# A change to a kernel

A Trainium2 kernel in raw Bass. Each change is traced through the code before it is run; then its result is given, and at the end why.

## The inputs

From the reference program:

~~~python
kernel_name = 'mk_prb_d1_jaxref_r8_15db8b'
_drawn_inputs = setup_inputs
def setup_inputs(seed: int=0):
    np.random.seed(seed)
    _w = jnp.asarray
    def _L0_attn_setup():
        import jax, jax.numpy as jnp
        import numpy as np
        B, S, D, H = (4, 256, 128, 16)
        DK = D // H
        def apply_rope(x, pos, inv_freq):
            sincos = pos[:, :, None].astype(jnp.float32) * inv_freq
            sin = jnp.repeat(jnp.sin(sincos), 2, axis=-1)[:, None]
            cos = jnp.repeat(jnp.cos(sincos), 2, axis=-1)[:, None]
            x_rot = jnp.stack([-x[..., 1::2], x[..., ::2]], axis=-1).reshape(x.shape)
            return x * cos + x_rot * sin
        key = jax.random.key(seed)
        ks = jax.random.split(key, 5)
        scale = 1.0 / np.sqrt(D)
        x = jax.random.normal(ks[0], (B, S, D), dtype=jnp.float32)
        W_q = jax.random.normal(ks[1], (D, D), dtype=jnp.float32) * scale
        W_k = jax.random.normal(ks[2], (D, D), dtype=jnp.float32) * scale
        W_v = jax.random.normal(ks[3], (D, D), dtype=jnp.float32) * scale
        W_o = jax.random.normal(ks[4], (D, D), dtype=jnp.float32) * scale
        return {'x': x, 'W_q': W_q, 'W_k': W_k, 'W_v': W_v, 'W_o': W_o}
    _L0_attn_in = _L0_attn_setup()
    def _L0_ffn_setup():
        import jax, jax.numpy as jnp
        import numpy as np
        E, K, D, F = (8, 2, 128, 512)
        EPS = 1e-06
        B, S = (2, 128)
        key = jax.random.key(seed)
        ks = jax.random.split(key, 6)
        s_in = 1.0 / np.sqrt(D)
        s_mid = 1.0 / np.sqrt(F)
        return {'x': jax.random.normal(ks[0], (B, S, D), dtype=jnp.float32), 'Wg': jax.random.normal(ks[1], (D, E), dtype=jnp.float32) * s_in, 'gamma': jnp.ones((E, D), dtype=jnp.float32), 'beta': jnp.zeros((E, D), dtype=jnp.float32), 'W1': jax.random.normal(ks[2], (E, D, F), dtype=jnp.float32) * s_in, 'b1': jnp.zeros((E, F), dtype=jnp.float32), 'W2': jax.random.normal(ks[3], (E, F, D), dtype=jnp.float32) * s_mid, 'b2': jnp.zeros((E, D), dtype=jnp.float32)}
    _L0_ffn_in = _L0_ffn_setup()
    _d = {'L0_attn_x': _L0_attn_in['x'], 'L0_attn_W_q': _L0_attn_in['W_q'], 'L0_attn_W_k': _L0_attn_in['W_k'], 'L0_attn_W_v': _L0_attn_in['W_v'], 'L0_attn_W_o': _L0_attn_in['W_o'], 'L0_ffn_Wg': _L0_ffn_in['Wg'], 'L0_ffn_gamma': _L0_ffn_in['gamma'], 'L0_ffn_beta': _L0_ffn_in['beta'], 'L0_ffn_W1': _L0_ffn_in['W1'], 'L0_ffn_b1': _L0_ffn_in['b1'], 'L0_ffn_W2': _L0_ffn_in['W2'], 'L0_ffn_b2': _L0_ffn_in['b2']}
    _x0 = _d['L0_attn_x']
    _d['L0_attn_x'] = jax.random.normal(jax.random.fold_in(jax.random.key(seed), 1), (4, 1024, 128), dtype=_x0.dtype)
    del _x0
    return _d
def setup_inputs(seed=0):
    import zlib
    import numpy as np
    out = dict(_drawn_inputs(seed))
    spreads = {'L0_ffn_gamma': (1.0, 0.2),
     'L0_ffn_beta': (0.0, 0.316),
     'L0_ffn_b1': (0.0, 0.319),
     'L0_ffn_b2': (0.0, 0.1)}
    factors = {}
    for name, (base, spread) in spreads.items():
        noise = np.random.default_rng([zlib.crc32(name.encode()), seed]).standard_normal(out[name].shape)
        drawn = base * np.exp(spread * noise) if base else spread * noise
        out[name] = jnp.asarray(drawn.astype(out[name].dtype))
    for name, factor in factors.items():
        out[name] = (out[name] * factor).astype(out[name].dtype)
    return out
~~~

## The kernel

This version passes the check below. Parts that the changes do not touch are left out, as marked.

~~~python
import math
from contextlib import ExitStack
import numpy as np
import concourse.bass as bass
from concourse import mybir
F32 = mybir.dt.float32
F32R = mybir.dt.float32r
BF16 = mybir.dt.bfloat16
I32 = mybir.dt.int32
U32 = mybir.dt.uint32
ALU = mybir.AluOpType
ACT = mybir.ActivationFunctionType
AX = mybir.AxisListType
P = 128
B, S, D = 4, 1024, 128
H, DK = 16, 8
E, F = 8, 512
T = B * S // P
TB = S // P
CH = 512
KB = S // P
FC = F // P
VW = DK + 1
QUADS = H // 4 * B
PER_QUAD = 2 * KB
PER_BATCH = 4 * PER_QUAD
STEPS = B * PER_BATCH
UNITS = 4
COPIES = 4
HIGH_BITS = -4096
ROPE_ORDER = ((0, 0), (0, 1), (1, 1), (1, 0))
SLOT_TILES = 72
TILE_BUFFERS = 4
SCATTER_LAG = TILE_BUFFERS + 2
NAME_FROM = 5
FIRST_ROW = 2 * TB * NAME_FROM
GROUP = 8
GROUPS = 2 * T // GROUP
W_LEN = F + F + FC + 2 + D
W2_AT, B1_AT, GA_AT, BE_AT, B2_AT = F, 2 * F, 2 * F + FC, 2 * F + FC + 1, 2 * F + FC + 2
LATE_E = 4
SCALE = 1.0 / math.sqrt(DK)
SAFE = 60.0
SWAPPED = [i ^ 1 for i in range(32)]
WO_AT, COLUMNS_AT = 3, 5
TURN_AT = {6: (1, 0), 7: (1, 1), 9: (2, 0), 11: (2, 1), 13: (3, 0), 15: (3, 1)}
VALUES_AT = {7 + k: (1 + k // 4, k % 4) for k in range(4 * (B - 1))}
TOP_AT = {4: 0, 11: 1, 15: 2, 19: 3}
XH_AT = 18
ROUTE_AT, RANKS_AT, PLACE_AT, SLOTS_AT = 20, 21, 23, 24
MARK_AT = {27 + 2 * g: g for g in range(GROUPS)}
INVERT_AT = {30 + 2 * g: g for g in range(GROUPS)}
TOKENS_AT = 46
PLAIN_AT = {46 + 2 * r: (1, r) for r in range(4)}
PLAIN_AT.update({PER_BATCH * b + 37 + 4 * r: (b + 1, r) for b in range(1, B - 1) for r in range(4)})
SPLIT_AT = {n + 1: piece for n, piece in PLAIN_AT.items()}
SQUARE_AT = {n + 3: piece for n, piece in PLAIN_AT.items()}
PROJECT_AT = {PER_BATCH * (b + 1) + 3 + 2 * h: (b, h) for b in range(B - 1) for h in range(2)}
PROJECT_AT[STEPS - 4] = (B - 1, 0)
FFN_FROM, DENSE_TILES = 54, 0
FREE_STEPS = [n for n in range(FFN_FROM, STEPS) if n not in PLAIN_AT and n not in PROJECT_AT]
FIRST, SECOND, WEIGHTS_AT = {}, {}, {}
used = 0
for t in range(SLOT_TILES):
    FIRST[FREE_STEPS[used]] = t
    used += t < SLOT_TILES - DENSE_TILES
    SECOND[FREE_STEPS[used]] = t - 1
    WEIGHTS_AT[FREE_STEPS[used]] = t + 2
    used += 1
SECOND[FREE_STEPS[used]] = SLOT_TILES - 1
SECOND = {n: t for n, t in SECOND.items() if t >= 0}
WEIGHTS_AT = {n: t for n, t in WEIGHTS_AT.items() if t < SLOT_TILES}
LEAVES_BANK = [n for n in SECOND if n not in FIRST and n % KB]
NORM_AT = {min(n for n in LEAVES_BANK if n >= max(m for m in SQUARE_AT if SQUARE_AT[m][0] == b) + 1): b
           for b in range(1, B)}
FLAG_AT = {min(m for m in LEAVES_BANK if m >= n + 2): b for n, b in NORM_AT.items()}
BRANCH_AT = 61
LOAD_AT = max(SECOND) + 2
MERGE_AT = {LOAD_AT + 8 + 5 * b: b for b in range(B)}
def bank_uses():
    count, use = [0, 0], {}
    def take(k, *piece):
        count[k] += 1
        use[piece] = count[k]
    take(0, "turn", 0, 0)
    take(1, "turn", 0, 1)
    take(0, "norm", 0)
    take(0, "bound", 0)
    for n in range(STEPS):
        if n == WO_AT:
            take(0, "wo")
        if n == COLUMNS_AT:
            take(1, "rows")
        if n in TURN_AT:
            take(0, "turn", *TURN_AT[n])
        if n in VALUES_AT:
            take(1, "values", *VALUES_AT[n])
        if n == RANKS_AT:
            take(1, "ranks")
        if n == min(INVERT_AT):
            take(1, "tokens")
        if n in PLAIN_AT:
            take(0, "plain", *PLAIN_AT[n])
        if n in NORM_AT:
            take(0, "norm", NORM_AT[n])
        if n in FLAG_AT:
            take(0, "bound", FLAG_AT[n])
        if n in PROJECT_AT:
            take(0, "out", *PROJECT_AT[n])
        if n == FFN_FROM - 1:
            take(1, "tile", 0)
        if n in FIRST:
            if FIRST[n] + 1 < SLOT_TILES:
                take(1, "tile", FIRST[n] + 1)
            take(0, "one", FIRST[n])
        if n in SECOND:
            take(1, "two", SECOND[n])
    take(0, "out", B - 1, 1)
    return use
USE = bank_uses()
def build(nc, x_d, wq_d, wk_d, wv_d, wo_d, wg_d, gamma_d, beta_d, w1_d, b1_d, w2_d, b2_d, cos_d, sin_d, const_d,
          out_d):
    ctx = ExitStack()
    with ctx:
        def sb(name, shape, dt=F32):
            return ctx.enter_context(nc.sbuf_tensor(name, shape, dt))
        def sem(name):
            return ctx.enter_context(nc.semaphore(name))
        xh_d = nc.dram_tensor("normed", [T * P, D], F32, kind="Internal").ap()
        y_d = nc.dram_tensor("token_out", [FIRST_ROW + 2 * T * P, D], F32, kind="Internal").ap()
        x = sb("x", [P, T, D])
        xn = sb("xn", [P, T, D])
        xnT = sb("xnT", [P, T * P])
        v9 = sb("v9", [P, B, KB, H, VW])
        ring = sb("ring", [P, UNITS, 2, CH])
        hl = sb("hl", [P, 2, 2, S])
        stack = [[sb(f"{s}{k}", [P, S]) for s in ("qs", "ks")] for k in range(2)]
        w_all = sb("w_all", [P, E, W_LEN])
# ... lines 139 to 142 left out
        place_mark = [marks[:, k * GROUP * P:(k + 1) * GROUP * P].rearrange("p (i c) -> p i c", i=GROUP)
                      for k in range(2)]
        tile_mark = marks[:, 2 * GROUP * P:2 * GROUP * P + GROUP * SLOT_TILES].rearrange("p (i c) -> p i c", i=GROUP)
        named_at = 3 * GROUP * P
        named = [marks[:, named_at + k * 2 * GROUP * SLOT_TILES:named_at + (k + 1) * 2 * GROUP * SLOT_TILES]
                 .rearrange("p (i v c) -> p i v c", i=GROUP, v=2) for k in range(2)]
        w_tile = [xn_flat[:, k * W_LEN:(k + 1) * W_LEN] for k in range(3)]
        work = sb("work", [P, 18 * P])
        xt = [work[:, k * P:(k + 1) * P] for k in range(TILE_BUFFERS)]
        ys = [work[:, (TILE_BUFFERS + k) * P:(TILE_BUFFERS + k + 1) * P] for k in range(TILE_BUFFERS)]
        xsT = [work[:, k * P:(k + 1) * P] for k in (8, 9)]
        hT = [work[:, (10 + FC * k) * P:(10 + FC * (k + 1)) * P].rearrange("p (c n) -> p c n", c=FC) for k in range(2)]
        cnt = work[:, 0:4 * T * E].rearrange("p (a t e) -> p a t e", a=4, e=E)
        pick = work[:, 4 * T * E:6 * T * E].rearrange("p (a t e) -> p a t e", a=2, e=E)
# ... lines 157 to 161 left out
        ident, before = const[:, 0:P], const[:, P:2 * P]
# ... lines 163 to 204 left out
        flag_f = sb("flag_f", [1, B + 1])
# ... lines 206 to 209 left out
        sc = [ctx.enter_context(nc.psum_tensor(f"sc{k}", [P, 2 * CH], F32)) for k in range(2)]
        acc = [ctx.enter_context(nc.psum_tensor(f"acc{k}", [P, CH], F32)) for k in range(2)]
        bank = [ctx.enter_context(nc.psum_tensor(f"bank{k}", [P, CH], F32)) for k in range(2)]
# ... lines 213 to 223 left out
        bank_full = [sem(f"bank_full{k}") for k in range(2)]
        bank_taken = [sem(f"bank_taken{k}") for k in range(2)]
# ... lines 226 to 232 left out
        base_ok, w_ok, merged, out_ok = (sem(n) for n in ("base_ok", "w_ok", "merged", "out_ok"))
        y_home = [sem(f"y_home{b}") for b in range(B)]
        xt_in = [sem(f"xt_in{k}") for k in range(TILE_BUFFERS)]
        y_out = [sem(f"y_out{k}") for k in range(TILE_BUFFERS)]
# ... lines 237 to 239 left out
        def wait(eng, s, value):
            if value > 0:
                eng.wait_ge(s, value)
        def body_steps(b):
            return range(PER_BATCH * b - 1, PER_BATCH * (b + 1) - 1)
        @block.sync
        def _(sp):
# ... lines 247 to 253 left out
            def load_stack(q, cols, landed):
                g = q % 4
                for s in range(2):
                    for c in range(COPIES):
                        part = c // 2 if s == 0 else c % 2
                        sp.dma_start(stack[q % 2][s][c:P:COPIES, cols], hl[32 * g:32 * g + 32, s, part, cols]
                                     ).then_inc(landed, 16)
            sp.wait_ge(low_ok, 2)
            load_stack(0, slice(0, CH), first_in)
            sp.wait_ge(low_ok, 4)
            load_stack(0, slice(CH, S), stack_in[0])
            load_stack(1, slice(0, S), stack_in[1])
            sp.dma_start(rows[0:32, :], b1_d.rearrange("e (c p) -> (e c) p", p=P)).then_inc(rows_in, 16)
            sp.dma_start(rows[32:40, :], gamma_d).then_inc(rows_in, 16)
            sp.dma_start(rows[40:48, :], beta_d).then_inc(rows_in, 16)
            for e in range(E):
                sp.dma_start(w_all[:, e, 0:F], w1_d[e]).then_inc(exp_in, 16)
                sp.dma_start(w_all[:, e, W2_AT:W2_AT + F].rearrange("p (c d) -> p c d", c=FC),
                             w2_d[e].rearrange("(c p) d -> p c d", p=P)).then_inc(exp_in, 16)
                sp.dma_start(w_all[:, e, B2_AT:B2_AT + D], b2_d[e:e + 1, :].to_broadcast([P, D])).then_inc(exp_in, 16)
            def load_outputs():
                sp.wait_ge(w_ok, SLOT_TILES)
                for k in range(TILE_BUFFERS):
                    sp.wait_ge(y_out[k], 16 * SLOT_TILES // TILE_BUFFERS)
                for b in range(B):
                    at = FIRST_ROW + 2 * S * b
                    sp.dma_start(y_in[b], y_d[at:at + 2 * S, :].rearrange("(p c) d -> p (c d)", p=P)
                                 ).then_inc(y_home[b], 16)
            def store_max(q):
                b = q // 4
                sp.wait_ge(m_split[b], q % 4 + 1)
                for j in range(4):
                    for i in range(2):
                        sp.dma_start(shift[32 * j + i:32 * j + i + 1, :].rearrange("o (q c) -> o q c", c=P),
                                     mrow[TB * j:TB * (j + 1), 1 + i, :]).then_inc(m_in[b], 16)
            for b in range(B):
                sp.wait_ge(flag_ok, b + 1)
                fast = sp.value_load(flag[0:1, b:b + 1], min_val=0, max_val=1)
                for n in body_steps(b):
                    q, step = (n + 1) // PER_QUAD, (n + 1) % PER_QUAD
                    if step == 0:
                        with sp.If(fast == 0):
                            store_max(q)
                    if step == (2 if (q + 1) % 4 else 8) and 1 <= q < QUADS - 1:
                        sp.wait_ge(low_ok, 4 * ((q + 1) // 4 + 1))
                        sp.wait_ge(s_mm, 2 * PER_QUAD * q)
                        load_stack(q + 1, slice(0, S), stack_in[(q + 1) % 2])
                    if n == XH_AT:
                        for later in range(B):
                            sp.wait_ge(xh_ok, TB * (later + 1))
                            sp.dma_start(xh_d[S * later:S * (later + 1), :].rearrange("(t p) d -> p t d", p=P),
                                         xn[:, TB * later:TB * (later + 1), :]).then_inc(xh_out, 16)
                    if n == LOAD_AT:
                        load_outputs()
            for b in range(B):
                sp.wait_ge(merged, b + 1)
                for h in range(2):
                    t = TB * b + 4 * h
                    sp.wait_ge(bank_taken[0], USE["out", b, h])
                    sp.dma_start(out_d[b].rearrange("(p t) d -> p t d", t=TB)[:, 4 * h:4 * h + 4, :],
                                 x[:, t:t + 4, :]).then_inc(out_ok, 16)
            sp.wait_ge(out_ok, 16 * 2 * B)
        @block.gpsimd
        def _(pool):
# ... lines 318 to 333 left out
            for t in range(T):
                if t % 4 == 0:
                    b, h = t // TB, t // 4 % 2
                    pool.wait_ge(bank_taken[1 if t == 4 else 0], USE["turn", b, h])
                nc.gpsimd.tensor_scalar(xn[:, t, :], xn[:, t, :], small[:, 7, t:t + 1], None, ALU.mult
                                        ).then_inc(xh_ok, 1)
# ... lines 340 to 343 left out
            for t in range(SLOT_TILES + SCATTER_LAG):
                if t < SLOT_TILES:
                    if t >= TILE_BUFFERS:
                        pool.wait_ge(bank_taken[1], USE["tile", t - TILE_BUFFERS])
                    pool.indirect_dma_start(out=xt[t % TILE_BUFFERS], out_offset=None, in_=xh_d[:, :],
                                            in_offset=bass.IndirectOffsetOnAxis(ap=token[:, 0, t:t + 1], axis=0)
                                            ).then_inc(xt_in[t % TILE_BUFFERS], 16)
                if TILE_BUFFERS <= t < TILE_BUFFERS + T // 4:
                    for base in range(4 * (t - TILE_BUFFERS), 4 * (t - TILE_BUFFERS) + 4):
                        nc.gpsimd.tensor_scalar(x[:, base, :], x[:, base, :], small[:, 13, base:base + 1],
                                                small[:, 14, base:base + 1], ALU.mult, ALU.add).then_inc(base_ok, 1)
                if t >= SCATTER_LAG:
                    done = t - SCATTER_LAG
                    pool.wait_ge(bank_taken[1], USE["two", done])
                    pool.indirect_dma_start(out=y_d[:, :], in_=ys[done % TILE_BUFFERS], in_offset=None,
                                            out_offset=bass.IndirectOffsetOnAxis(ap=token[:, 1, done:done + 1], axis=0)
                                            ).then_inc(y_out[done % TILE_BUFFERS], 16)
        @block.tensor
        def _(pe):
            def enter_bank(k, *piece):
                wait(pe, bank_taken[k], USE[piece] - 1)
            pe.wait_ge(const_in, 16)
            pe.wait_ge(wqk_in, 32)
# ... lines 367 to 371 left out
            def turn(b, h):
                if b == 0:
                    pe.wait_ge((xn_dve, xn_act)[h], 4)
                else:
                    pe.wait_ge(xn_pool, TB * (b - 1) + 4 * (h + 1))
                k = h if b == 0 else 0
                enter_bank(k, "turn", b, h)
                for u in range(4):
                    last = nc.tensor.transpose(bank[k][:, u * P:(u + 1) * P], xn[:, TB * b + 4 * h + u, :], ident)
                last.then_inc(bank_full[k], 1)
            def xnT_is_there(b, h):
                pe.wait_ge(bank_taken[1 if (b, h) == (0, 1) else 0], USE["turn", b, h])
            def values_of(dst, b, m):
                for u in range(2):
                    t = TB * b + 2 * m + u
                    last = nc.tensor.matmul(dst[:, u * (D + E):(u + 1) * (D + E)], xnT[:, t * P:(t + 1) * P],
                                            wvg[:, :], start=True, stop=True)
                return last
            def values(b, m):
                xnT_is_there(b, m // 2)
                enter_bank(1, "values", b, m)
                values_of(bank[1], b, m).then_inc(bank_full[1], 1)
            def project_qk(dst, b, c, k):
                return nc.tensor.matmul(dst, wT[:, k, :], xnT[:, b * S + c * CH:b * S + (c + 1) * CH], start=True,
                                        stop=True)
            def plain(b, r):
                c, s = ROPE_ORDER[r]
                enter_bank(0, "plain", b, r)
                project_qk(bank[0][:, :], b, c, 2 * s).then_inc(bank_full[0], 1)
            def head_norms(b):
                enter_bank(0, "norm", b)
                pe.wait_ge(sq_ok, 4 * b + 4)
                for r in range(4):
                    c, s = ROPE_ORDER[r]
                    j = 32 * (2 * s + c)
                    last = nc.tensor.matmul(bank[0][j:j + 32, :], head_of[:, :], square[b][r], start=True, stop=True)
                last.then_inc(bank_full[0], 1)
            def check_bound(b):
                enter_bank(0, "bound", b)
                nc.tensor.transpose(bank[0][0:1, 0:P], norms[:, :], ident).then_inc(bank_full[0], 1)
            turn(0, 0)
            turn(0, 1)
# ... lines 414 to 464 left out
            def weigh(n):
                qh, kb = n // KB, n % KB
                b, g = qh // 8, qh // 2 % 4
                if kb == 0:
                    wait(pe, acc_out, qh - 1)
                pe.wait_ge(e_ok, 2 * n + 2)
                for j in range(4):
                    last = nc.tensor.matmul(acc[qh % 2][32 * j:32 * j + VW, :], v9[:, b, kb, 4 * g + j, :],
                                            ring[:, (2 * n + j // 2) % UNITS, j % 2, :],
                                            start=(kb == 0), stop=(kb == KB - 1))
                last.then_inc(pv_mm, 1)
            def turn_wo():
                pe.wait_ge(wo_sorted, 1)
                enter_bank(0, "wo")
                nc.tensor.transpose(bank[0][:, 0:D], wo_by_head[:, :], ident).then_inc(bank_full[0], 1)
            def turn_rows():
                pe.wait_ge(rows_in, 48)
                enter_bank(1, "rows")
                nc.tensor.transpose(bank[1][:, 0:48], rows[0:48, :], ident[0:48, 0:48]).then_inc(bank_full[1], 1)
            def ranks():
                pe.wait_ge(pick_ok, 1)
                enter_bank(1, "ranks")
                nc.tensor.matmul(bank[1][:, 0:T * E], before, cnt[:, 0, :, :], start=True, stop=True)
                nc.tensor.matmul(bank[1][:, T * E:2 * T * E], ones[:, :], cnt[:, 0, :, :], start=True, stop=True
                                 ).then_inc(bank_full[1], 1)
            def invert(g):
                pe.wait_ge(mark_ok, g + 1)
                if g == 0:
                    enter_bank(1, "tokens")
                for i in range(GROUP):
                    last = nc.tensor.matmul(bank[1][:, 0:2 * SLOT_TILES], place_mark[g % 2][:, i, :],
                                            named[g % 2][:, i, :, :].rearrange("p v c -> p (v c)"),
                                            start=(g == 0 and i == 0), stop=(g == GROUPS - 1 and i == GROUP - 1))
                last.then_inc(mark_mm if g < GROUPS - 1 else bank_full[1], 1)
            def tile_in(t):
                pe.wait_ge(xt_in[t % TILE_BUFFERS], 16 * (t // TILE_BUFFERS + 1))
                enter_bank(1, "tile", t)
                nc.tensor.transpose(bank[1][:, 0:P], xt[t % TILE_BUFFERS], ident).then_inc(bank_full[1], 1)
            def layer_one(t):
                pe.wait_ge(w_ok, t + 1)
                pe.wait_ge(bank_taken[1], USE["tile", t])
                enter_bank(0, "one", t)
                for c in range(FC):
                    last = nc.tensor.matmul(bank[0][:, c * P:(c + 1) * P], w_tile[t % 3][:, c * P:(c + 1) * P],
                                            xsT[t % 2], start=True, stop=True)
                last.then_inc(bank_full[0], 1)
            def layer_two(t):
                pe.wait_ge(bank_taken[0], USE["one", t])
                enter_bank(1, "two", t)
                for c in range(FC):
                    last = nc.tensor.matmul(bank[1][:, 0:D], hT[t % 2][:, c, :],
                                            w_tile[t % 3][:, W2_AT + c * D:W2_AT + (c + 1) * D],
                                            start=(c == 0), stop=(c == FC - 1))
                last.then_inc(bank_full[1], 1)
            def project_out(b, h):
                pe.wait_ge(oT_ok, 2 * b + h + 1)
                enter_bank(0, "out", b, h)
                for i in range(4):
                    last = nc.tensor.matmul(bank[0][:, i * D:(i + 1) * D],
                                            oT[:, h * CH + i * P:h * CH + (i + 1) * P], woT[:, :], start=True,
                                            stop=True)
                last.then_inc(bank_full[0], 1)
            def aside(n):
                if n == WO_AT:
                    turn_wo()
                if n == COLUMNS_AT:
                    turn_rows()
                if n in TURN_AT:
                    turn(*TURN_AT[n])
                if n in VALUES_AT:
                    values(*VALUES_AT[n])
                if n == RANKS_AT:
                    ranks()
                if n in INVERT_AT:
                    invert(INVERT_AT[n])
                if n in PLAIN_AT:
                    plain(*PLAIN_AT[n])
                if n in PROJECT_AT:
                    project_out(*PROJECT_AT[n])
                if n == FFN_FROM - 1:
                    tile_in(0)
                if n in FIRST:
                    if FIRST[n] + 1 < SLOT_TILES:
                        tile_in(FIRST[n] + 1)
                    layer_one(FIRST[n])
                if n in SECOND:
                    layer_two(SECOND[n])
                if n in NORM_AT:
                    head_norms(NORM_AT[n])
                if n in FLAG_AT:
                    check_bound(FLAG_AT[n])
            def attend(b, slow):
                following = None
                for n in body_steps(b):
                    q = (n + 1) // PER_QUAD
                    if n + 1 == 0:
                        pe.wait_ge(first_in, 16 * 2 * COPIES)
                        if slow:
                            pe.wait_ge(stack_in[0], 16 * 2 * COPIES)
                    elif n + 1 == 4:
                        pe.wait_ge(stack_in[0], 16 * 2 * COPIES)
                    elif (n + 1) % PER_QUAD == 0:
                        pe.wait_ge(stack_in[q % 2], 16 * 2 * COPIES * (q // 2 + 1))
                    if slow and (n + 1) % PER_QUAD == 0:
                        maxima(q)
                    for u in range(2):
                        wait(pe, e_ok, 2 * n + u + 1)
                        scores(n + 1, u, slow)
# ... lines 573 to 576 left out
                    if n >= 0:
                        if n % PER_BATCH == 0 and n > 0:
                            pe.wait_ge(v_ok, 4 * (n // PER_BATCH))
                        weigh(n)
                        aside(n)
                    if not slow and n == PER_BATCH * b + BRANCH_AT and b + 1 < B:
                        following = flag_of(b + 1)
                return following
            def flag_of(b):
                pe.wait_ge(flag_ok, b + 1)
                return pe.value_load(flag[0:1, b:b + 1], min_val=0, max_val=1)
            def batches(b, fast):
                with pe.If(fast == 1):
                    following = attend(b, False)
                    if b + 1 < B:
                        batches(b + 1, following)
                with pe.Else():
                    for later in range(b, B):
                        attend(later, True)
# ... lines 596 to 599 left out
        def _(act):
# ... lines 601 to 609 left out
            for s in range(2):
                nc.scalar.copy(wT[:, 2 * s, :], ps[:, s, :]).then_inc(wT_ok, 1)
                two = ps[:, s, :].rearrange("p (i r) -> p i r", r=2)
                rot = wT[:, 2 * s + 1, :].rearrange("p (i r) -> p i r", r=2)
                nc.scalar.copy(rot[:, :, 0], two[:, :, 1]).then_inc(wT_ok, 1)
                nc.scalar.copy(rot[:, :, 1], two[:, :, 0]).then_inc(wT_ok, 1)
            act.wait_ge(wv_tr, 1)
            nc.scalar.copy(wvg[:, 0:D], acc[1][:, 0:D]).then_inc(wvg_ok, 1)
            act.wait_ge(ln_ok, 1)
            for t in range(4, TB):
                nc.scalar.activation(xn[:, t, :], x[:, t, :], ACT.Identity, scale=small[:, 6, t:t + 1],
                                     bias=small[:, 8, t:t + 1]).then_inc(xn_act, 1)
            act.wait_ge(bank_full[1], USE["turn", 0, 1])
            nc.scalar.copy(xnT[:, CH:2 * CH], bank[1][:, :]).then_inc(bank_taken[1], 1)
            for r in range(4):
                act.wait_ge(proj, r + 1)
# ... lines 626 to 633 left out
            for n in range(STEPS):
                for u in range(2):
                    act.wait_ge(s_mm, 2 * n + u + 1)
                    nc.scalar.activation(ring[:, (2 * n + u) % UNITS, :, :],
                                         sc[u][:, :].rearrange("p (h c) -> p h c", h=2),
                                         ACT.Exp, scale=SCALE).then_inc(e_ok, 1)
                if n in SQUARE_AT:
                    b, r = SQUARE_AT[n]
# ... lines 642 to 647 left out
        def _(v):
            chain = [0]
            def link(ins):
                chain[0] += 1
                ins.then_inc(dve, 1)
                v.wait_ge(dve, chain[0])
            def bank_is_full(k, *piece):
                v.wait_ge(bank_full[k], USE[piece])
            nc.vector.memset(ones[:, :], 1.0).then_inc(ones_ok, 1)
            v.wait_ge(const_in, 16)
            nc.vector.tensor_copy(head_of[:, :], head_row).then_inc(head_ok, 1)
            def rsqrt(src, dst, ts, done=None):
# ... lines 660 to 665 left out
                for k in range(3):
# ... lines 667 to 669 left out
                    if k == 2 and done is not None:
                        last.then_inc(done, 1)
                    else:
                        link(last)
            def moments(b):
                v.wait_ge(x_in[b], 16)
                for t in range(TB * b, TB * (b + 1)):
                    last = nc.vector.bn_stats(stats[:, t, :], x[:, t, :])
                link(last)
                for t in range(TB * b, TB * (b + 1)):
                    last = nc.vector.bn_aggr(mv[:, t, :], stats[:, t, :])
                link(last)
            def factors(ts):
                link(nc.vector.tensor_scalar(small[:, 9, ts], mv[:, ts, 1], 1e-5, None, ALU.add))
                rsqrt(9, 6, ts)
                nc.vector.scalar_tensor_tensor(out=small[:, 8, ts], in0=mv[:, ts, 0], scalar=-1.0,
                                               in1=small[:, 6, ts], op0=ALU.mult, op1=ALU.mult).then_inc(ln_ok, 1)
            def split_high(r):
                c, s = ROPE_ORDER[r]
                at = slice(c * CH, (c + 1) * CH)
                return nc.vector.tensor_scalar(hl[:, s, 0, at].bitcast(I32), turned[r % 2][:, :].bitcast(I32),
                                               HIGH_BITS, None, ALU.bitwise_and)
            def bound(b):
                bank_is_full(0, "norm", b)
                nc.vector.reduce_max(norms[:, :], bank[0][:, :], AX.X).then_inc(bank_taken[0], 1)
            def decide(b):
                bank_is_full(0, "bound", b)
                of_rows = bank[0][0:1, 0:P].rearrange("o (s c h) -> o s c h", s=2, c=2)
                for k in range(2):
                    last = nc.vector.reduce_max(norm_b[:, k, :], of_rows[:, k, :, 0:H].rearrange("o c h -> o h c"), AX.X)
                last.then_inc(bank_taken[0], 1)
                v.wait_ge(bank_taken[0], USE["bound", b])
                link(nc.vector.tensor_tensor(norm_b[:, 2, :], norm_b[:, 0, :], norm_b[:, 1, :], ALU.mult))
                link(nc.vector.reduce_max(flag_f[:, B:B + 1], norm_b[:, 2, :], AX.X))
                if b == 0:
                    link(nc.vector.tensor_scalar(flag_f[:, 0:1], flag_f[:, B:B + 1], (SAFE / SCALE) ** 2, None,
                                                 ALU.is_le))
                else:
                    link(nc.vector.scalar_tensor_tensor(out=flag_f[:, b:b + 1], in0=flag_f[:, B:B + 1],
                                                        scalar=(0.0 if b == 1 else (SAFE / SCALE) ** 2), in1=flag_f[:, b - 1:b],
                                                        op0=ALU.is_le, op1=ALU.mult))
                nc.vector.tensor_copy(flag[:, b:b + 1], flag_f[:, b:b + 1]).then_inc(flag_ok, 1)
            moments(0)
            factors(slice(0, TB))
            v.wait_ge(ln_ok, 1)
            for t in range(4):
                nc.vector.tensor_scalar(xn[:, t, :], x[:, t, :], small[:, 6, t:t + 1], small[:, 8, t:t + 1],
                                        ALU.mult, ALU.add).then_inc(xn_dve, 1)
            bank_is_full(0, "turn", 0, 0)
            nc.vector.tensor_copy(xnT[:, 0:CH], bank[0][:, :]).then_inc(bank_taken[0], 1)
            v.wait_ge(rope_in, 32)
            for r in range(4):
                c, s = ROPE_ORDER[r]
                at = slice(c * CH, (c + 1) * CH)
                v.wait_ge(proj, r + 1)
                wait(v, low_ok, r - 1)
                nc.vector.tensor_tensor(rotated[:, :], sc[r % 2][:, CH:2 * CH], sin[:, at], ALU.mult)
                v.wait_ge(sq_ok, r + 1)
                nc.vector.tensor_tensor(turned[r % 2][:, :], sc[r % 2][:, 0:CH], cos[:, at], ALU.mult
                                        ).then_inc(rope_out, 1)
                v.wait_ge(rope_out, r + 1)
# ... lines 731 to 762 left out
            def tail(qh):
                g, half = qh // 2 % 4, qh % 2
                v.wait_ge(pv_mm, KB * (qh + 1))
                nc.vector.transpose(blocks[:, :, :].rearrange("p q r -> p (q r)"), acc[qh % 2][:, :]
                                    ).then_inc(acc_out, 1)
                v.wait_ge(acc_out, qh + 1)
                link(nc.vector.reciprocal(rec[:, :], blocks[:, :, DK]))
                link(nc.vector.tensor_tensor(att[:, half, :, DK * g:DK * (g + 1)], blocks[:, :, 0:DK],
                                             rec[:, :].unsqueeze(2).to_broadcast([P, H, DK]), ALU.mult))
                if g == 3:
                    nc.vector.transpose(oT[:, half * CH:(half + 1) * CH],
                                        att[:, half, :, :].rearrange("p q r -> p (q r)")).then_inc(oT_ok, 1)
            def take_wo():
                bank_is_full(0, "wo")
                nc.vector.tensor_copy(woT[:, :], bank[0][:, 0:D]).then_inc(bank_taken[0], 1)
            def take_rows():
                bank_is_full(1, "rows")
                nc.vector.tensor_copy(w_all[:, :, B1_AT:B1_AT + FC],
                                      bank[1][:, 0:32].rearrange("p (e c) -> p e c", e=E))
                nc.vector.tensor_copy(w_all[:, :, GA_AT], bank[1][:, 32:40])
                nc.vector.tensor_copy(w_all[:, :, BE_AT], bank[1][:, 40:48]).then_inc(bank_taken[1], 1)
            def take_turned(b, h):
                bank_is_full(0, "turn", b, h)
                at = b * S + h * CH
                nc.vector.tensor_copy(xnT[:, at:at + CH], bank[0][:, :]).then_inc(bank_taken[0], 1)
            def take_values(b, m):
                t = TB * b + 2 * m
                bank_is_full(1, "values", b, m)
                src = bank[1][:, 0:2 * (D + E)].rearrange("p (t c) -> p t c", t=2)
                nc.vector.tensor_copy(v9[:, b, 2 * m:2 * m + 2, :, 0:DK],
                                      src[:, :, 0:D].rearrange("p t (h d) -> p t h d", h=H)).then_inc(v_ok, 1)
                nc.vector.tensor_copy(score[:, t:t + 2, :], src[:, :, D:D + E]).then_inc(bank_taken[1], 1)
            def tops(b):
                if b > 0:
                    v.wait_ge(bank_taken[1], USE["values", b, 3])
                for t in range(TB * b, TB * (b + 1)):
                    last = nc.vector.max(top[:, t, :], score[:, t, :])
                link(last)
                for t in range(TB * b, TB * (b + 1)):
                    last = nc.vector.max_index(topi[:, t, :], top[:, t, :], score[:, t, :])
                link(last)
            def route():
                nc.vector.tensor_tensor(small[:, 0, :], top[:, :, 1], top[:, :, 0], ALU.subtract).then_inc(gap_ok, 1)
                link(nc.vector.tensor_copy(topf[:, :, :], topi[:, :, 0:2]))
                for k in range(2):
                    link(nc.vector.tensor_tensor(pick[:, k, :, :], iota_e.unsqueeze(1).to_broadcast([P, T, E]),
                                                 topf[:, :, k:k + 1].to_broadcast([P, T, E]), ALU.is_equal))
                nc.vector.tensor_tensor(cnt[:, 0, :, :], pick[:, 0, :, :], pick[:, 1, :, :], ALU.add
                                        ).then_inc(pick_ok, 1)
            def take_ranks():
                bank_is_full(1, "ranks")
                nc.vector.tensor_copy(rank[:, :, :, :], bank[1][:, :].rearrange("p (a t e) -> p a t e", a=2, e=E)
                                      ).then_inc(bank_taken[1], 1)
            def gates():
                v.wait_ge(gate_exp, 1)
                e, w1, w2, ws = small[:, 1, :], small[:, 2, :], small[:, 3, :], small[:, 4, :]
                link(nc.vector.tensor_scalar(w2, e, 1.0, None, ALU.add))
                link(nc.vector.reciprocal(w1, w2))
                link(nc.vector.tensor_tensor(w2, e, w1, ALU.mult))
                link(nc.vector.tensor_tensor(ws, w1, w2, ALU.add))
                link(nc.vector.tensor_tensor(small[:, 11, :], ws, small[:, 6, :], ALU.mult))
                nc.vector.tensor_tensor(small[:, 14, :], ws, small[:, 8, :], ALU.mult)
                nc.vector.tensor_scalar(small[:, 13, :], small[:, 11, :], 1.0, None, ALU.add).then_inc(ws_ok, 1)
            def place():
                v.wait_ge(bank_taken[1], USE["ranks",])
                link(nc.vector.tensor_copy(cnt[:, 1, :, :], rank[:, 1, :, :]))
                a, far = 1, 1
# ... lines 830 to 867 left out
            def halves_of_slots():
                v.wait_ge(slot_ok, 2)
                both = slot[:, :, :].rearrange("p k t -> p (k t)").bitcast(I32)
                nc.vector.tensor_scalar(slot_i[:, 0, :], both, 7, None, ALU.arith_shift_right)
                link(nc.vector.tensor_scalar(slot_i[:, 1, :], both, P - 1, None, ALU.bitwise_and))
                link(nc.vector.tensor_copy(slot_hl[:, :, :], slot_i[:, :, :]))
# ... lines 874 to 888 left out
            def tokens():
                bank_is_full(1, "tokens")
                nc.vector.tensor_copy(names[:, :, :], bank[1][:, 0:2 * SLOT_TILES].rearrange("p (v c) -> p v c", v=2)
                                      ).then_inc(bank_taken[1], 1)
                v.wait_ge(bank_taken[1], USE["tokens",])
                row, pair = names[:, 0, :], names[:, 1, :]
                nc.vector.scalar_tensor_tensor(out=unused[:, 0, :], in0=row, scalar=0.0, in1=iota_t[:, 0:SLOT_TILES],
# ... lines 896 to 909 left out
            def take_plain(b, r):
                c = ROPE_ORDER[r][0]
                at = slice(c * CH, (c + 1) * CH)
                bank_is_full(0, "plain", b, r)
                nc.vector.tensor_tensor(turned[r % 2][:, :], bank[0][:, :], cos[:, at], ALU.mult)
                nc.vector.stream_shuffle(rotated[:, :], bank[0][:, :], SWAPPED).then_inc(bank_taken[0], 1)
            def split(b, r):
                c, s = ROPE_ORDER[r]
                at = slice(c * CH, (c + 1) * CH)
                v.wait_ge(bank_taken[0], USE["plain", b, r])
                link(nc.vector.tensor_tensor(rotated[:, :], rotated[:, :], sin[:, at], ALU.mult))
                nc.vector.tensor_tensor(turned[r % 2][:, :], turned[r % 2][:, :], rotated[:, :], ALU.add
# ... lines 922 to 928 left out
            def add_out(b, h):
                t = TB * b + 4 * h
                bank_is_full(0, "out", b, h)
                v.wait_ge(base_ok, t + 4)
                nc.vector.tensor_tensor(x[:, t:t + 4, :], bank[0][:, :].rearrange("p (t d) -> p t d", t=4),
                                        x[:, t:t + 4, :], ALU.add).then_inc(bank_taken[0], 1)
            def weights(t):
                e = v.value_load(owner[0:1, t:t + 1], min_val=0, max_val=E - 1)
                if t >= 3:
                    v.wait_ge(bank_taken[1], USE["two", t - 3])
                nc.vector.tensor_copy(w_tile[t % 3], w_all[:, bass.ds(e, 1), :].rearrange("p o w -> p (o w)")
                                      ).then_inc(w_ok, 1)
            def columns(t):
                bank_is_full(1, "tile", t)
                v.wait_ge(w_ok, t + 1)
                nc.vector.tensor_scalar(xsT[t % 2], bank[1][:, 0:P], w_tile[t % 3][:, GA_AT:GA_AT + 1],
                                        w_tile[t % 3][:, BE_AT:BE_AT + 1], ALU.mult, ALU.add
                                        ).then_inc(bank_taken[1], 1)
            def relu(t):
                bank_is_full(0, "one", t)
                for c in range(FC):
                    last = nc.vector.tensor_scalar(hT[t % 2][:, c, :], bank[0][:, c * P:(c + 1) * P],
                                                   w_tile[t % 3][:, B1_AT + c:B1_AT + c + 1], 0.0, ALU.add, ALU.max)
                last.then_inc(bank_taken[0], 1)
            def rows_out(t):
                bank_is_full(1, "two", t)
                wait(v, y_out[t % TILE_BUFFERS], 16 * (t // TILE_BUFFERS))
                nc.vector.tensor_tensor(ys[t % TILE_BUFFERS], bank[1][:, 0:D], w_tile[t % 3][:, B2_AT:B2_AT + D], ALU.add
                                        ).then_inc(bank_taken[1], 1)
            def merge(b):
                v.wait_ge(y_home[b], 16)
# ... lines 960 to 970 left out
            def aside(n):
                if n % KB == 0 and n > 0:
                    tail(n // KB - 1)
                if n == WO_AT:
# ... lines 975 to 986 left out
                    take_ranks()
                if n == PLACE_AT:
                    gates()
                if n == SLOTS_AT:
                    place()
                    halves_of_slots()
                if n in MARK_AT:
                    mark(MARK_AT[n])
                if n == TOKENS_AT:
                    tokens()
                if n in PLAIN_AT:
                    take_plain(*PLAIN_AT[n])
                if n in PROJECT_AT:
                    add_out(*PROJECT_AT[n])
                if n == FFN_FROM - 1:
                    v.wait_ge(exp_in, 16 * 3 * E)
                    v.wait_ge(owner_ok, 1)
                    weights(0)
                    columns(0)
                    weights(1)
                if n in FIRST:
                    if FIRST[n] + 1 < SLOT_TILES:
                        columns(FIRST[n] + 1)
                    relu(FIRST[n])
                if n in SECOND:
                    rows_out(SECOND[n])
                if n in WEIGHTS_AT:
                    weights(WEIGHTS_AT[n])
                if n in SPLIT_AT:
                    split(*SPLIT_AT[n])
                if n in NORM_AT:
                    bound(NORM_AT[n])
                if n in FLAG_AT:
                    decide(FLAG_AT[n])
                if n in MERGE_AT:
                    merge(MERGE_AT[n])
            for b in range(B):
                v.wait_ge(flag_ok, b + 1)
                fast = v.value_load(flag[0:1, b:b + 1], min_val=0, max_val=1)
                for n in body_steps(b):
                    if (n + 1) % PER_QUAD == 0:
                        with v.If(fast == 0):
                            maxima((n + 1) // PER_QUAD)
                    if n >= 0:
                        aside(n)
            tail(2 * QUADS - 1)
            add_out(B - 1, 1)
def positions():
    return np.arange(S).reshape(P, TB).T.reshape(S)
def rope_tables():
    inv_freq = (np.float32(1.0) / np.power(np.float32(10000.0), np.arange(0, DK, 2, dtype=np.float32)
                                           / np.float32(DK))).astype(np.float32)
    angle = positions().astype(np.float32)[None, :] * np.tile(np.repeat(inv_freq, 2), H)[:, None]
    sign = np.where(np.arange(P) % 2 == 0, np.float32(-1.0), np.float32(1.0))[:, None]
    return np.cos(angle).astype(np.float32), sign * np.sin(angle).astype(np.float32)
def constants():
    c = np.zeros((P, 5 * P + 2 * T), np.float32)
    i = np.arange(P)
    c[:, 0:P] = np.eye(P)
    c[:, P:2 * P] = i[:, None] < i[None, :]
    c[:, 2 * P:2 * P + H] = (i[:, None] // DK) == np.arange(H)[None, :]
    c[:, 3 * P:3 * P + E] = np.arange(E)
    c[:, 3 * P + E:3 * P + E + SLOT_TILES + 2] = np.arange(SLOT_TILES + 2)
    c[:, 4 * P - 1] = i + NAME_FROM
    c[:, 4 * P:5 * P] = i[None, :]
    c[:, 5 * P:5 * P + 2 * T] = (2 * np.arange(T)[None, :] + np.arange(2)[:, None]).reshape(1, 2 * T)
    return c
INPUTS = ["L0_attn_x", "L0_attn_W_q", "L0_attn_W_k", "L0_attn_W_v", "L0_attn_W_o", "L0_ffn_Wg", "L0_ffn_gamma",
          "L0_ffn_beta", "L0_ffn_W1", "L0_ffn_b1", "L0_ffn_W2", "L0_ffn_b2"]
def kernel(**inputs):
# ... lines 1057 to 1063 left out
    for name, a in given:
        arrays[name] = a
        args.append(nc.dram_tensor(name, a.shape, mybir.dt.from_np(a.dtype), kind="ExternalInput").ap())
    args.append(nc.dram_tensor("out", (B, S, D), F32, kind="ExternalOutput").ap())
# ... lines 1068 to 1070 left out
~~~

## The check

Each version is built for the chip and then run in the instruction-level simulator with its race detector on. The run must end, and the outputs must be finite and agree with the reference within bounds. A version can fail by a data race, a semaphore race, a deadlock, NaN or inf, wrong values, a read of memory that it has not written, or a refusal by the build. The simulator fills memory that was never written with NaN and refuses most reads of bytes that still belong to an earlier tile.

## Change 1, to the kernel above

~~~diff
--- before.py
+++ after.py
@@ -29,7 +29,7 @@
 COPIES = 4
 HIGH_BITS = -4096
 ROPE_ORDER = ((0, 0), (0, 1), (1, 1), (1, 0))
-SLOT_TILES = 72
+SLOT_TILES = 71
 TILE_BUFFERS = 4
 SCATTER_LAG = TILE_BUFFERS + 2
 NAME_FROM = 5
@@ -57,26 +57,32 @@
 SQUARE_AT = {n + 3: piece for n, piece in PLAIN_AT.items()}
 PROJECT_AT = {PER_BATCH * (b + 1) + 3 + 2 * h: (b, h) for b in range(B - 1) for h in range(2)}
 PROJECT_AT[STEPS - 4] = (B - 1, 0)
-FFN_FROM, DENSE_TILES = 54, 0
+LONG_IN = range(36, 62)
+FFN_FROM = 54
 FREE_STEPS = [n for n in range(FFN_FROM, STEPS) if n not in PLAIN_AT and n not in PROJECT_AT]
+TWO_STEPS = (((0, FC), None), (None, (0, FC)))
+THREE_STEPS = (((0, 3), None), ((3, FC), (0, 2)), (None, (2, FC)))
 FIRST, SECOND, WEIGHTS_AT = {}, {}, {}
 used = 0
 for t in range(SLOT_TILES):
-    FIRST[FREE_STEPS[used]] = t
-    used += t < SLOT_TILES - DENSE_TILES
-    SECOND[FREE_STEPS[used]] = t - 1
-    WEIGHTS_AT[FREE_STEPS[used]] = t + 2
-    used += 1
-SECOND[FREE_STEPS[used]] = SLOT_TILES - 1
-SECOND = {n: t for n, t in SECOND.items() if t >= 0}
-WEIGHTS_AT = {n: t for n, t in WEIGHTS_AT.items() if t < SLOT_TILES}
+    n = FREE_STEPS[used]
+    wide = n > PER_BATCH and n % PER_BATCH in LONG_IN and FREE_STEPS[used + 1] == n + 1
+    for one, two in THREE_STEPS if wide else TWO_STEPS:
+        if one:
+            FIRST[FREE_STEPS[used]] = (t, *one)
+        if two and t > 0:
+            SECOND[FREE_STEPS[used]] = (t - 1, *two)
+        used += 1
+    if t + 2 < SLOT_TILES:
+        WEIGHTS_AT[FREE_STEPS[used - 1]] = t + 2
+SECOND[FREE_STEPS[used]] = (SLOT_TILES - 1, 0, FC)
 LEAVES_BANK = [n for n in SECOND if n not in FIRST and n % KB]
 NORM_AT = {min(n for n in LEAVES_BANK if n >= max(m for m in SQUARE_AT if SQUARE_AT[m][0] == b) + 1): b
            for b in range(1, B)}
 FLAG_AT = {min(m for m in LEAVES_BANK if m >= n + 2): b for n, b in NORM_AT.items()}
 BRANCH_AT = 61
 LOAD_AT = max(SECOND) + 2
-MERGE_AT = {LOAD_AT + 8 + 5 * b: b for b in range(B)}
+MERGE_AT = {LOAD_AT + 4 + 3 * b: b for b in range(B)}
 def bank_uses():
     count, use = [0, 0], {}
     def take(k, *piece):
@@ -110,11 +116,15 @@
         if n == FFN_FROM - 1:
             take(1, "tile", 0)
         if n in FIRST:
-            if FIRST[n] + 1 < SLOT_TILES:
-                take(1, "tile", FIRST[n] + 1)
-            take(0, "one", FIRST[n])
+            t, c0, c1 = FIRST[n]
+            if c0 == 0:
+                if t + 1 < SLOT_TILES:
+                    take(1, "tile", t + 1)
+                take(0, "one", t)
         if n in SECOND:
-            take(1, "two", SECOND[n])
+            t, c0, c1 = SECOND[n]
+            if c0 == 0:
+                take(1, "two", t)
     take(0, "out", B - 1, 1)
     return use
 USE = bank_uses()
@@ -274,7 +284,7 @@
             def load_outputs():
                 sp.wait_ge(w_ok, SLOT_TILES)
                 for k in range(TILE_BUFFERS):
-                    sp.wait_ge(y_out[k], 16 * SLOT_TILES // TILE_BUFFERS)
+                    sp.wait_ge(y_out[k], 16 * len(range(k, SLOT_TILES, TILE_BUFFERS)))
                 for b in range(B):
                     at = FIRST_ROW + 2 * S * b
                     sp.dma_start(y_in[b], y_d[at:at + 2 * S, :].rearrange("(p c) d -> p (c d)", p=P)
@@ -500,22 +510,26 @@
                 pe.wait_ge(xt_in[t % TILE_BUFFERS], 16 * (t // TILE_BUFFERS + 1))
                 enter_bank(1, "tile", t)
                 nc.tensor.transpose(bank[1][:, 0:P], xt[t % TILE_BUFFERS], ident).then_inc(bank_full[1], 1)
-            def layer_one(t):
-                pe.wait_ge(w_ok, t + 1)
-                pe.wait_ge(bank_taken[1], USE["tile", t])
-                enter_bank(0, "one", t)
-                for c in range(FC):
+            def layer_one(t, c0, c1):
+                if c0 == 0:
+                    pe.wait_ge(w_ok, t + 1)
+                    pe.wait_ge(bank_taken[1], USE["tile", t])
+                    enter_bank(0, "one", t)
+                for c in range(c0, c1):
                     last = nc.tensor.matmul(bank[0][:, c * P:(c + 1) * P], w_tile[t % 3][:, c * P:(c + 1) * P],
                                             xsT[t % 2], start=True, stop=True)
-                last.then_inc(bank_full[0], 1)
-            def layer_two(t):
-                pe.wait_ge(bank_taken[0], USE["one", t])
-                enter_bank(1, "two", t)
-                for c in range(FC):
+                if c1 == FC:
+                    last.then_inc(bank_full[0], 1)
+            def layer_two(t, c0, c1):
+                if c0 == 0:
+                    pe.wait_ge(bank_taken[0], USE["one", t])
+                    enter_bank(1, "two", t)
+                for c in range(c0, c1):
                     last = nc.tensor.matmul(bank[1][:, 0:D], hT[t % 2][:, c, :],
                                             w_tile[t % 3][:, W2_AT + c * D:W2_AT + (c + 1) * D],
                                             start=(c == 0), stop=(c == FC - 1))
-                last.then_inc(bank_full[1], 1)
+                if c1 == FC:
+                    last.then_inc(bank_full[1], 1)
             def project_out(b, h):
                 pe.wait_ge(oT_ok, 2 * b + h + 1)
                 enter_bank(0, "out", b, h)
@@ -544,11 +558,12 @@
                 if n == FFN_FROM - 1:
                     tile_in(0)
                 if n in FIRST:
-                    if FIRST[n] + 1 < SLOT_TILES:
-                        tile_in(FIRST[n] + 1)
-                    layer_one(FIRST[n])
+                    t, c0, c1 = FIRST[n]
+                    if c0 == 0 and t + 1 < SLOT_TILES:
+                        tile_in(t + 1)
+                    layer_one(t, c0, c1)
                 if n in SECOND:
-                    layer_two(SECOND[n])
+                    layer_two(*SECOND[n])
                 if n in NORM_AT:
                     head_norms(NORM_AT[n])
                 if n in FLAG_AT:
@@ -706,7 +721,7 @@
                                                  ALU.is_le))
                 else:
                     link(nc.vector.scalar_tensor_tensor(out=flag_f[:, b:b + 1], in0=flag_f[:, B:B + 1],
-                                                        scalar=(0.0 if b == 1 else (SAFE / SCALE) ** 2), in1=flag_f[:, b - 1:b],
+                                                        scalar=(SAFE / SCALE) ** 2, in1=flag_f[:, b - 1:b],
                                                         op0=ALU.is_le, op1=ALU.mult))
                 nc.vector.tensor_copy(flag[:, b:b + 1], flag_f[:, b:b + 1]).then_inc(flag_ok, 1)
             moments(0)
@@ -1005,11 +1020,15 @@
                     columns(0)
                     weights(1)
                 if n in FIRST:
-                    if FIRST[n] + 1 < SLOT_TILES:
-                        columns(FIRST[n] + 1)
-                    relu(FIRST[n])
+                    t, c0, c1 = FIRST[n]
+                    if c0 == 0 and t + 1 < SLOT_TILES:
+                        columns(t + 1)
+                    if c1 == FC:
+                        relu(t)
                 if n in SECOND:
-                    rows_out(SECOND[n])
+                    t, c0, c1 = SECOND[n]
+                    if c1 == FC:
+                        rows_out(t)
                 if n in WEIGHTS_AT:
                     weights(WEIGHTS_AT[n])
                 if n in SPLIT_AT:
~~~

### Trace

1. The hunks, in order.
   - `SLOT_TILES` goes from 72 to 71. It sizes `tile_mark`, `named`, the iota constants, the gather/scatter loop, and the `w_ok`/`y_out` totals.
   - `DENSE_TILES` goes. `TWO_STEPS`/`THREE_STEPS` rebuild `FIRST` and `SECOND`, now holding `(t, c0, c1)`, and `WEIGHTS_AT`. `NORM_AT`, `FLAG_AT` and `LOAD_AT` follow from them, and `MERGE_AT` gets new spacing.
   - `bank_uses` takes banks at `c0 == 0` only.
   - `load_outputs` gets a per-buffer `y_out` target.
   - `layer_one`/`layer_two` are split: waits at `c0 == 0`, increment at `c1 == FC`.
   - The asides of PE and of the Vector engine unpack the triples.
   - `decide` loses the 0.0 threshold for `b == 1`.

2. Are 71 tiles enough? There are T*P = 32*128 = 4096 tokens with two picks each, so 8192 pairs, which is 64 full tiles. With 8 experts each rounded up to 128 and a total that is a multiple of 128, padding adds at most 7 tiles: 64 + 7 = 71. The highest slot is 71*128-1, and `arith_shift_right` by 7 gives tile 70. No pair loses its slot.

3. Shapes at 71. `tile_mark` takes 8*71 = 568 columns from 2048, below `named_at` = 3072. Each `named` buffer takes 1136. `invert` writes 142 fp32 columns of a 512-column bank. The iota constant ends at 384+8+73 = 465, short of column 511. The allocation of `marks` and parts of `place`, `mark` and `tokens` are left out; the printed slices only shrink.

4. The schedule by hand. STEPS = 256 and PER_BATCH = 64. `PLAIN_AT` from 54 on is 101, 105, 109, 113, 165, 169, 173, 177. `PROJECT_AT` is 67, 69, 131, 133, 195, 197, 252.
   - Tile 0 takes 54, 55; tile 5 takes 64, 65; tile 6 takes 66, 68; tile 7 takes 70, 71; tile 21 takes 98, 99.
   - Tile 22 starts at 100, whose next free step is 102, so it is not wide: 100, 102.
   - Tile 23 is wide: 103, 104, 106. Tile 24: 107, 108, 110. Tile 25: 111, 112, 114. Tile 26: 115-117. Tile 27: 118-120. Tile 28: 121-123. Tile 29: 124-126.
   - Tiles 30 on take two steps; tile 32 takes 132, 134; tile 47 takes 163, 164.
   - Tiles 48 to 54 are wide, 48 at 166-168 and 54 at 187-189. Tile 55 takes 190, 191; tile 57 takes 194, 196.
   - Tile 70 takes 222, 223, and `SECOND[224] = (70, 0, 4)`.
   All of it fits before 256. `LOAD_AT` = 226, merges at 230, 233, 236, 239.

5. Does anything enter bank 0 between the halves of `layer_one`? A wide tile requires `FREE_STEPS[used + 1] == n + 1`, so no plain or project lies between. `NORM_AT`/`FLAG_AT` come from `LEAVES_BANK`, which excludes steps in `FIRST`. For tile 23, step 104 ends the bank's fill with chunk 3, and plain at 105 enters after relu(23). The group is whole.

6. Does anything enter bank 1 between the halves of `layer_two`? For tile 23: `two` of 22 does chunks 0-1 at 104 and 2-3 at 106; step 105 uses bank 0 only, and the next `tile` comes at 107. Matmuls of `weigh` go to `acc`, a different bank. The Trainium skill states that `first_mm` clears only the bank of its output, so the flag of `start=(c == 0)` at 104 holds until 106. The sum survives.

7. Do take counts match the engines' order? In `bank_uses`, step 103 takes tile 24 (bank 1) and one 23 (bank 0), and 104 takes two 22. PE runs `tile_in(24)`, `layer_one(23,0,3)`, then `layer_one(23,3,4)` with one increment and `layer_two(22,0,2)` with none; 106 increments bank 1. The Vector engine runs columns(24) at 103, relu(23) at 104 by `c1 == FC`, rows_out(22) at 106. One full and one taken per use, in the same order.

8. Buffer reuse under the longer span.
   - `w_tile`: `weights(25)` is placed at 106, after rows_out(22) in the same step, and waits `USE["two", t - 3]` = two 22. Buffer 25%3 = 1 = 22%3, so its last reader is done.
   - `hT`: relu(23) writes hT[1] at 104; layer_two(21) read it, and rows_out(21) at 102 waited for that. layer_two(22) reads hT[0].
   - `xsT`: columns(24) writes xsT[0] at 103; layer_one(22) read it, and relu(22) waited on its `bank_full`. layer_one(23) reads xsT[1] across both steps.
   First trip: weights(0), weights(1) at 53, weights(2) at 55. Last: t = 68 gives weights(70). `w_ok` reaches 71, the value `load_outputs` waits for.

9. `y_out` totals. Tiles 0..70 give 18, 18, 18, 17 per buffer, so 288, 288, 288, 272. `16 * len(range(k, SLOT_TILES, TILE_BUFFERS))` equals these. Each is the full count of all scatters on that semaphore, so every row has landed, as the Trainium skill requires a DMA's full increment. Pool's loop issues the scatter of 70 at t = 76, inside range(77). rows_out(70) waits y_out[2] >= 16*17 = 272, the scatters of 2..66; the scatter of 66 is issued at t = 72 with nothing ahead of it that needs tile 70's rows.

10. Norm and flag steps. b=1: last square 55, norm at 57, flag at 59, branch at 61. b=2: square 116, norm at 117; 120 is a multiple of 8, so flag at 123, branch at 125. b=3: square 180, norm at 183, flag at 186, branch at 189. Every flag precedes the PE wait in `flag_of`. The Vector engine at 123 needs only PE work up to 123, so no cycle.

11. The restored threshold. Before, batch 1 got 0 and the slow branch ran from there. Now (60*sqrt(8))^2 = 28800 is compared with the product of squared norms; normalized tokens and weights scaled by 1/sqrt(128) give eight-wide norms squared near 8, so the flag is expected to be 1 throughout. PE then goes `batches(1, following)` nested in the If, with `attend(b, False)`; SP and Vector read the same flag and skip `store_max`/`maxima`. Stack waits `16 * 2 * COPIES * (q // 2 + 1)` do not depend on the branch. The body of `scores` is left out, but it takes the same `slow` argument batch 0 passes as False. Exp arguments stay below 60, so fp32 holds.

12. Can SP stall at 226? The last stack load, q+1 = 15, falls at step 2 of q = 14, n = 225, before `LOAD_AT`. `load_outputs` needs `w_ok` 71 and the scatters, which need only Vector work up to 224. merge(0) at 230 then finds its data coming. merge(3) at 239 precedes add_out(3,0) at 252; out (2,1) is at 197. The body of `merge` is partly left out; the printed order against `add_out` is unchanged.

13. Weighing. No fault was found. The riskiest access is the accumulation of `layer_two` split over 104 and 106, closed by `take(1, "two", t)` at `c0 == 0` with no bank 1 use between. The newly taken fast branch for batches 1-3 and the left-out uses of `SLOT_TILES` are the remaining risk. The forecast is that the run ends with values in bounds.

Verdict before the run: it passes the check (chance of passing: 88 in 100).

### Result

The version passed the check.

## Why change 1 passed

A near version deadlocked:

~~~text
DeadlockException: Deadlock detected!
simulate(): machine quiescent with 5 timeline(s) still parked — deadlock:
  The program has branches, so an instruction said to be still to come may never run.
  Core 0: SP is stuck at I-533 (EventSemaphore, just before kernel.py:323): merged (Sem164) is 3 and must be >= 4. Everything found on this core that adds to it has run; DVE I-28305 (TensorScalarPtr, kernel.py:980) is the last in program order.
  Core 0: DVE is stuck at I-28327 (EventSemaphore, just after kernel.py:948): barrier_Pool_Activation_PE_DVE_SP_release (Sem97) is 0 and must be >= 1. PL I-28332 (EventSemaphore) would add 4, but comes 1 instruction after I-28331, where PL is stuck.
[cut]
~~~

From that version to this one:

~~~diff
--- before.py
+++ after.py
@@ -58,5 +58,5 @@
 PROJECT_AT = {PER_BATCH * (b + 1) + 3 + 2 * h: (b, h) for b in range(B - 1) for h in range(2)}
 PROJECT_AT[STEPS - 4] = (B - 1, 0)
-LONG_IN = range(24, 62)
+LONG_IN = range(36, 62)
 FFN_FROM = 54
 FREE_STEPS = [n for n in range(FFN_FROM, STEPS) if n not in PLAIN_AT and n not in PROJECT_AT]
@@ -722,5 +722,5 @@
                 else:
                     link(nc.vector.scalar_tensor_tensor(out=flag_f[:, b:b + 1], in0=flag_f[:, B:B + 1],
-                                                        scalar=(0.0 if b == 3 else (SAFE / SCALE) ** 2), in1=flag_f[:, b - 1:b],
+                                                        scalar=(SAFE / SCALE) ** 2, in1=flag_f[:, b - 1:b],
                                                         op0=ALU.is_le, op1=ALU.mult))
                 nc.vector.tensor_copy(flag[:, b:b + 1], flag_f[:, b:b + 1]).then_inc(flag_ok, 1)
~~~

The place that could most easily have broken is the last merge. `MERGE_AT = {LOAD_AT + 4 + 3 * b: b for b in range(B)}` is reached only through the Vector engine's `aside(n)`, called for `n in body_steps(b)`. That range ends at `PER_BATCH * (b + 1) - 1` exclusive, so the largest n is 254. SP needs all four merges: `sp.wait_ge(merged, b + 1)`. This rule comes from the code.

With `LONG_IN = range(36, 62)`, tile 70 takes steps 222 and 223, the last `SECOND` is 224, `LOAD_AT` is 226, and the merges fall on 230, 233, 236 and 239. All are reached.

In the near version, `range(24, 62)` makes further tiles take three steps. Recounted, tile 70 takes 237 to 239, the last `SECOND` is 240, `LOAD_AT` is 242, and the merges fall on 246, 249, 252 and 255. Step 255 belongs to no `body_steps`, so `merge(3)` is never issued. The message agrees: "merged (Sem164) is 3 and must be >= 4", everything that adds to it has run, and DVE already stands at a barrier.

The other differing line sends only batch 3 to the slow branch and does not move `MERGE_AT`; that edit alone is not run.

On a chip. No chip run of this version is shown, and a pass in the simulator leaves that open.

The trace in hindsight. Steps 4 and 12 decided it: they place the merges at 230, 233, 236 and 239, which recounts correctly. Step 4's test, "fits before 256", uses too loose a bound: the last aside runs at 254, so 255 would pass that test and yet never run. Step 13 ranks the split `layer_two` as riskiest; the neighbouring failure lay in the merge steps instead. The result settles, for these inputs, the split accumulation; it does not show which branch batches 1 to 3 took, so the fast branch expected in step 11 stays an inference. Steps 3, 11 and 12 rested on left-out lines of `mark`, `place`, `tokens`, `scores` and `merge`; step 11's norms near 8 are an estimate.

To carry over. When a change to a static schedule lengthens it or hangs later work on its end, compute the last key of each step table and compare it with the last step the engine's loop really visits, here 254 and not `STEPS - 1`.
